# A change to a kernel

A Trainium2 kernel in raw Bass. Each change is traced through the code before it is run; then its result is given, and at the end why.

## The inputs

From the reference program:

~~~python
kernel_name = 'mk_flamingo_gated_d2_seqx_r4_fb84e5'
~~~

The reference program's inputs, by name, type and shape:

~~~text
x: float32 [16, 100, 512]
ctx_512: float32 [16, 361, 128]
g_xattn: float32 [2]
g_ffn: float32 [2]
L0_xattn_Wq: float32 [2048, 512]
L0_xattn_w_kc_q: float32 [16, 128, 384]
L0_xattn_w_kc_kv: float32 [16, 128, 128]
L0_xattn_W_qr: float32 [16, 384, 64]
L0_xattn_W_kr: float32 [16, 128, 64]
L0_xattn_Wo: float32 [512, 2048]
L0_ffn_w_gate: float32 [2048, 512]
L0_ffn_w_up: float32 [2048, 512]
L0_ffn_w_down: float32 [512, 2048]
L1_xattn_Wq: float32 [512, 512]
L1_xattn_Wkv_expand: float32 [1024, 128]
L1_xattn_Wout: float32 [512, 512]
L1_ffn_Wr: float32 [512, 7]
L1_ffn_br: float32 [7]
L1_ffn_gate_bias: float32 [7]
L1_ffn_Wup: float32 [7, 512, 512]
L1_ffn_bup: float32 [7, 512]
L1_ffn_Wgate: float32 [7, 512, 512]
L1_ffn_bgate: float32 [7, 512]
L1_ffn_Wdown: float32 [7, 512, 512]
L1_ffn_bdown: float32 [7, 512]
L1_ffn_Wsu: float32 [512, 512]
L1_ffn_bsu: float32 [512]
L1_ffn_Wsg: float32 [512, 512]
L1_ffn_bsg: float32 [512]
L1_ffn_Wsd: float32 [512, 512]
L1_ffn_bsd: float32 [512]
~~~

## The kernel

This version passes the check below. Parts that the changes do not touch are left out, as marked.

~~~python
from contextlib import ExitStack
import concourse.bass as bass
from concourse import mybir
from concourse.alu_op_type import AluOpType as ALU
F32 = mybir.dt.float32
F32R = mybir.dt.float32r
BF16 = mybir.dt.bfloat16
ACT = mybir.ActivationFunctionType
AX = mybir.AxisListType
B, S, D = 16, 100, 512
L, DC = 361, 128
LE = L + L % 2
KC = D // 128
EPS = 1e-5
H0, DK, CQ, R = 16, 128, 384, 64
PAIRS = H0 // 2
CB = CQ // 128
LC, LCN = 121, 3
HB = B // 2
# ... lines 20 to 36 left out
        self.rstd = self.sbuf("rstd", [S, B])
        self.nmr = self.sbuf("minus_mean_rstd", [S, B])
        self.stats = self.sbuf("bn_stats", [S, B, 6])
        self.std = self.sbuf("std", [S, B])
        self.ps = ctx.enter_context(nc.psum_tensor("banks", [128, 8, 512], F32))
# ... lines 42 to 56 left out
        self.rstd = core.sem(tag + "_rstd")
# ... lines 58 to 84 left out
def latent_attention(core, half, x_in, ctx_in, g_x, g_f, w_pack, rope_q, rope_k, first):
    nc, ps = core.nc, core.ps
# ... lines 87 to 89 left out
    with ExitStack() as own:
# ... lines 91 to 114 left out
        raw = flat[0:LC, 0:HB * LCN * DC].rearrange("p (b c d) -> p b c d", b=HB, c=LCN)
        trigk = wts[1][0:LC, 0:2 * LCN * DC].rearrange("p (t c d) -> p t c d", t=2, c=LCN)
        turned = wts[1][0:LC, 2 * LCN * DC:4 * LCN * DC].rearrange("p (i c d) -> p i c d", i=2, c=LCN)
        xn = [wts[1][0:S, 4 * LCN * DC + i * D:4 * LCN * DC + (i + 1) * D] for i in range(2)]
        ns = NormSems(core, tag)
# ... lines 120 to 122 left out
        turn, kv_roped = sem("turn"), sem("kv_roped")
        kv_t, kv_high, kv_low = sem("kv_transposed"), sem("kv_high"), sem("kv_low")
        normed, x_t, x_high, x_low = sem("normed"), sem("x_transposed"), sem("x_high"), sem("x_low")
# ... lines 126 to 130 left out
        with nc.Block() as block:
# ... lines 132 to 166 left out
            def _(pool):
# ... lines 168 to 179 left out
                pool.wait_ge(tabs, 32 if not first else 64)
                pool.wait_ge(kv_loaded, 16 * LCN)
                half_d = DC // 2
                for i in range(HB):
                    t = turned[:, i % 2]
                    pool.tensor_tensor(kv[:, i], raw[:, i], trigk[:, 0], ALU.mult).then_inc(turn, 1)
                    pool.tensor_tensor(t[:, :, 0:half_d], raw[:, i, :, half_d:DC],
                                       trigk[:, 1, :, 0:half_d], ALU.mult).then_inc(turn, 1)
                    pool.tensor_tensor(t[:, :, half_d:DC], raw[:, i, :, 0:half_d],
                                       trigk[:, 1, :, half_d:DC], ALU.mult).then_inc(turn, 1)
                    pool.wait_ge(turn, 3 * (i + 1))
                    pool.tensor_tensor(kv[:, i], kv[:, i], t, ALU.add).then_inc(kv_roped, 1)
            def low_parts(dve, i):
                dve.wait_ge(x_high, i + 1)
                dve.tensor_tensor(xtl[:, :, i * S:(i + 1) * S],
                                  ps[:, i % 2, 0:KC * S].rearrange("p (k s) -> p k s", k=KC),
                                  xth[:, :, i * S:(i + 1) * S].bitcast(F32), ALU.subtract).then_inc(x_low, 1)
                dve.wait_ge(kv_high, i + 1)
                dve.tensor_tensor(kvl[:, i, 0:L], ps[:, 2 + i % 2, 0:L], kvh[:, i, 0:L].bitcast(F32),
                                  ALU.subtract).then_inc(kv_low, 1)
            @block.vector
            def _(dve):
                if first:
                    dve.wait_ge(x_loaded, 16)
                norm_stats_dve(dve, core, ns, tiles)
                for i, t in enumerate(tiles):
                    if i >= 2:
                        dve.wait_ge(x_t, i - 1)
                    dve.tensor_scalar(xn[i % 2], core.x[:, t, :], core.rstd[:, t:t + 1],
                                      core.nmr[:, t:t + 1], ALU.mult, ALU.add).then_inc(normed, 1)
                    if i >= 1:
                        low_parts(dve, i - 1)
                for k, (w, high, low) in enumerate(parts0):
                    dve.wait_ge(w_high, k + 1)
                    dve.tensor_tensor(low, w, high.bitcast(F32), ALU.subtract).then_inc(w_split, 1)
                low_parts(dve, HB - 1)
            @block.tensor
            def _(pe):
                if first:
                    pe.wait_ge(ident_zero, 2)
                for i in range(HB):
# ... lines 221 to 223 left out
                    for k in range(KC):
                        mm = pe.transpose(ps[:, i % 2, k * S:(k + 1) * S], xn[i % 2][:, k * 128:(k + 1) * 128],
                                          core.ident[0:S, 0:S])
                    mm.then_inc(x_t, 1)
# ... lines 228 to 265 left out
        with nc.Block() as block:
            @block.sync
            def _(sp):
                sp.dma_start(wts[1][:], w_pack[1]).then_inc(w_in[1], 16)
                with sp.Fori(1, PAIRS // 2) as i:
                    for par in range(2):
                        n = i * 2 + par
                        sp.wait_ge(k_psum, (n - 1) * UNITS)
                        sp.dma_start(wts[par][:], w_pack[n]).then_inc(w_in[par], 16)
            @block.gpsimd
            def _(pool):
                def split(n, i, par):
# ... lines 278 to 280 left out
                    pool.tensor_tensor(wqh[:].rearrange("p k c -> p (k c)"), w["q"],
                                       core.zero[:, 0:1].to_broadcast([128, KC * 256]), ALU.add).then_inc(w_high, 1)
                    pool.wait_ge(w_high, n * 2 + 1)
                    pool.tensor_tensor(wql[:].rearrange("p k c -> p (k c)"), w["q"],
                                       wqh[:].rearrange("p k c -> p (k c)").bitcast(F32),
                                       ALU.subtract).then_inc(w_split, 1)
                    pool.wait_ge(b_psum, n * UNITS * CB)
                    pool.tensor_tensor(wch[:], w["kc"], core.zero[:, 0:1].to_broadcast([128, 2 * CQ]),
                                       ALU.add).then_inc(w_high, 1)
                    pool.wait_ge(w_high, n * 2 + 2)
                    pool.tensor_tensor(wcl[:], w["kc"], wch[:].bitcast(F32),
                                       ALU.subtract).then_inc(w_split, 1)
# ... lines 293 to 297 left out
            def _(pe):
                def project(n, u, blocks=range(KC)):
                    run, h = u // 2, u % 2
                    if u >= 2 and 0 in blocks:
                        pe.wait_ge(a_low, n * UNITS + u - 1)
                    for k in blocks:
                        xs = slice(run * NT, (run + 1) * NT)
                        wc = slice(h * 128, (h + 1) * 128)
# ... lines 306 to 308 left out
                    if KC - 1 in blocks:
                        mm.then_inc(a_psum, 1)
                def widen(n, u, c):
                    h, k = u % 2, u * CB + c
                    if c == 0:
                        pe.wait_ge(a_low, n * UNITS + u + 1)
                    if k >= 2:
                        pe.wait_ge(b_done, (n * UNITS * CB + k - 1) * 2)
                    wc = slice(h * CQ + c * 128, h * CQ + (c + 1) * 128)
                    for j, (a, b) in enumerate(((wch, qh), (wch, ql), (wcl, qh))):
                        mm = pe.matmul(ps[:, B_BANKS[k % 2], 0:NT], a[:, wc], b[:, u % 2, :],
                                       start=(j == 0), stop=(j == 2))
                    mm.then_inc(b_psum, 1)
                def narrow(n, run, w, part, parts):
                    steps = [(v, c) for c in range(CB) for v in range(2)]
                    each = len(steps) // parts
                    if part == 0:
                        pe.wait_ge(b_done, (n * UNITS + 2 * run + 2) * CB * 2)
                    for j in range(part * each, (part + 1) * each):
                        v, c = steps[j]
                        for h in range(2):
                            mm = pe.matmul(ps[h * R:(h + 1) * R, C_BANKS[run], 0:NT], w["r"][:, v, c, h, :],
                                           roped[:, h, v, c, :], start=(j == 0), stop=(j == 2 * CB - 1),
                                           skip_group_check=True)
                        if j == 2 * CB - 1:
                            mm.then_inc(c_psum, 1)
                        elif run == 0 and v == 1:
                            mm.then_inc(c_block, 1)
# ... lines 337 to 344 left out
                def scores(n, j):
# ... lines 346 to 349 left out
                    qs = slice(b * S, (b + 1) * S)
# ... lines 351 to 388 left out
                def pair(n, i, par, last=False):
# ... lines 390 to 393 left out
                    widen(n, 0, 0)
                    widen(n, 0, 1)
                    project(n, 2, lo)
                    widen(n, 0, 2)
                    project(n, 2, hi)
                    widen(n, 1, 0)
                    widen(n, 1, 1)
                    project(n, 3, lo)
                    widen(n, 1, 2)
                    project(n, 3, hi)
                    widen(n, 2, 0)
                    widen(n, 2, 1)
                    narrow(n, 0, w, 0, 1)
                    widen(n, 2, 2)
                    wout(w, 0)
                    absorb(n, 0, w)
                    widen(n, 3, 0)
                    wout(w, 1)
                    for s in range(SLOTS):
                        if s < ITEMS:
                            scores(n, s)
                        if s in WIDEN_LAST:
                            widen(n, 3, 1 + WIDEN_LAST.index(s))
# ... lines 417 to 422 left out
                        if s in NARROW:
                            narrow(n, 1, w, NARROW.index(s), len(NARROW))
                        if 2 <= s < ITEMS + 2:
                            turn_probs(n, s - 2)
                        if s in AHEAD and not last:
# ... lines 428 to 434 left out
                pair(PAIRS - 1, PAIRS // 2 - 1, 1, last=True)
            @block.scalar
            def _(act):
# ... lines 438 to 450 left out
                def wout_high(n, h):
                    act.wait_ge(m_psum, n * 2 + h + 1)
                    act.activation(mh[:, h, :], ps[:, 4 + h, :], ACT.Copy,
                                   scale=core.gates[:, 0:1]).then_inc(m_high, 1)
                def pair(n, last=False, early=True):
# ... lines 456 to 462 left out
                    for s in range(SLOTS):
                        if s < ITEMS:
# ... lines 465 to 467 left out
                            act.activation(prob[:, s % 4, 0:L], ps[0:S, s % 2, 0:L], ACT.Exp,
                                           bias=nmax[:, s % 4:s % 4 + 1],
                                           accum_out=sums[:, s % 4:s % 4 + 1]).then_inc(s_exp, 1)
# ... lines 471 to 492 left out
                        if s in AHEAD and not last:
# ... lines 494 to 500 left out
                pair(PAIRS - 1, last=True, early=False)
            @block.vector
            def _(dve):
                def low(n, u):
                    dve.wait_ge(a_high, n * UNITS + u + 1)
                    dve.tensor_tensor(ql[:, u % 2, :], ps[:, u % 2, 0:NT], qh[:, u % 2, :].bitcast(F32),
                                      ALU.subtract).then_inc(a_low, 1)
                def rope(n, u, c):
# ... lines 509 to 515 left out
                    for v in range(2):
                        dve.tensor_tensor(
# ... lines 518 to 520 left out
                            ALU.mult).then_inc(b_done, 1)
                def qk_low(n, run, h):
                    dve.wait_ge(k_high, n * UNITS + 2 * run + h + 1)
                    rs = slice(run * NT, (run + 1) * NT)
                    dve.tensor_tensor(kl[:, h, rs], ps[:, K_BANKS[run][h], 0:NT],
                                      kh[:, h, rs].bitcast(F32), ALU.subtract).then_inc(k_low, 1)
                def wout_low(n, h):
                    dve.wait_ge(m_high, n * 2 + h + 1)
                    dve.scalar_tensor_tensor(out=ml[:, h, :], in0=ps[:, 4 + h, :],
                                             scalar=core.gates[:, 0:1], in1=mh[:, h, :].bitcast(F32),
                                             op0=ALU.mult, op1=ALU.subtract).then_inc(m_low, 1)
                def pair(n, last=False):
# ... lines 533 to 545 left out
                    for s in range(SLOTS):
                        if s < ITEMS:
                            dve.wait_ge(s_psum, n * ITEMS + s + 1)
                            dve.tensor_reduce(nmax[:, s % 4:s % 4 + 1], ps[0:S, s % 2, 0:L], AX.X, ALU.max,
                                              negate=True).then_inc(s_max, 1)
                        if 1 <= s < ITEMS + 1:
                            j = s - 1
                            dve.wait_ge(s_exp, n * ITEMS + j + 1)
                            dve.reciprocal(rsum[:, j % 4:j % 4 + 1], sums[:, j % 4:j % 4 + 1]).then_inc(s_rec, 1)
                            dve.wait_ge(s_rec, n * ITEMS + j + 1)
                            dve.tensor_scalar(prob[:, j % 4, 0:L], prob[:, j % 4, 0:L],
                                              rsum[:, j % 4:j % 4 + 1], None, ALU.mult).then_inc(s_norm, 1)
                        if s in WIDEN_LAST:
                            rope(n, 3, 1 + WIDEN_LAST.index(s))
                        if s in (MIX - 2, MIX - 1):
                            wout_low(n, s - MIX + 2)
                        if s in (ABSORB + 1, ABSORB + 2):
                            qk_low(n, 1, s - ABSORB - 1)
                        if s in range(MIX, MIX + ITEMS, 2):
                            b = (s - MIX) // 2
                            dve.wait_ge(v_high, n * HB + b + 1)
                            dve.tensor_tensor(cl[:, b % 2, :, :].rearrange("p h s -> p (h s)"),
                                              ps[:, V_BANK, 0:2 * S],
                                              ch[:, b % 2, :, :].rearrange("p h s -> p (h s)").bitcast(F32),
                                              ALU.subtract).then_inc(v_low, 1)
                        if s in range(OUT, OUT + ITEMS, 2):
                            b = (s - OUT) // 2
                            dve.wait_ge(o_psum, n * HB + b + 1)
                            x = core.x[:, b0 + b, :]
                            dve.tensor_tensor(x, x, ps[0:S, O_BANK, :], ALU.add).then_inc(o_add, 1)
                        if s in AHEAD and not last:
                            low(n + 1, AHEAD.index(s))
                low(0, 0)
                low(0, 1)
                with dve.Fori(0, PAIRS // 2 - 1) as i:
                    for par in range(2):
                        pair(i * 2 + par)
                pair(PAIRS - 2)
                pair(PAIRS - 1, last=True)
DI = 2048
IC = DI // 128
NC = DI // 512
ROUND = 12582912.0
W_COUNT = float(DI * D)
def quantised_ffn(core, w_ffn):
    nc, ps = core.nc, core.ps
    tag = "qf_"
    GATE, UP, DOWN = range(3)
    with ExitStack() as own:
        def sb(name, shape, dt=F32):
            return core.sbuf(tag + name, shape, dt, own)
        def sem(name):
            return core.sem(tag + name)
        raw = sb("raw_weights", [128, 2, KC * DI])
        wq = sb("sign_weights", [128, 3, KC * DI], BF16)
        xqt = sb("x_quant_t", [128, KC, B * S], BF16)
        wsum, wscale, winv = sb("w_abs_sums", [128, 3]), sb("w_scale", [128, 3]), sb("w_inverse", [128, 3])
        ones = sb("ones", [128, 128])
        identb = sb("identity_bf16", [128, 128], BF16)
        rnd = sb("rounder", [128, 1])
        xmax, xscale, xinv = sb("x_max", [S, B]), sb("x_scale", [S, B]), sb("x_inverse", [S, B])
        gscale, uscale = sb("gate_scale", [S, B]), sb("up_scale", [S, B])
        hmax, hscale, hinv = sb("h_max", [S, 2]), sb("h_scale", [S, 2]), sb("h_inverse", [S, 2])
        oscale = sb("out_scale", [S, 2])
        dscale = sb("down_scale", [128, 1])
# ... lines 611 to 618 stand in the diff
        w_abs, w_tot, w_inv, w_small = sem("w_abs"), sem("w_total"), sem("w_inv"), sem("w_small")
        w_up, w_clip, w_done = sem("w_scaled"), sem("w_clipped"), sem("w_done")
        n_done, n_max, n_small, n_mul, n_q = sem("normed"), sem("x_absmax"), sem("x_small"), sem("x_scaled"), sem("x_quant")
        x_t, x_done = sem("x_transposed"), sem("x_t_out")
        scales = sem("scales")
        def psb(t):
            return ps[:, t % 2, :].bitcast(BF16)[:, 0:KC * S].rearrange("p (k s) -> p k s", k=KC)
# ... lines 626 to 656 stand in the diff
                small = [0]
                def chain(ins):
                    small[0] += 1
                    ins.then_inc(w_small, 1)
                    dve.wait_ge(w_small, small[0])
                def inverse(m):
                    dve.wait_ge(w_tot, m + 1)
                    chain(dve.tensor_scalar(wscale[:, m:m + 1], ps[:, 5 + m, 0:1], 1.0 / W_COUNT, EPS,
# ... lines 665 to 709 stand in the diff
                                  ALU.mult).then_inc(scales, 1)
# ... lines 711 to 730 stand in the diff
        t_psum, t_out = sem("h_t_psum"), sem("h_t_out")
        o_psum, o_add = sem("out_psum"), sem("out_added")
        def pst(half):
            return ps[:, 4 + half, :].bitcast(BF16)[:, 0:IC // 2 * S].rearrange("p (k s) -> p k s", k=IC // 2)
# ... lines 735 to 742 stand in the diff
                            for k in range(KC):
                                mm = pe.matmul(ps[0:S, bank + c % 2, :], xqt[:, k, bass.ds(t * S, S)],
# ... lines 745 to 751 stand in the diff
                            pe.wait_ge(t_out, t * 2 + half - 1)
                        for k in range(IC // 2):
                            i = half * (IC // 2) + k
# ... lines 755 to 772 stand in the diff
                def own_scale(t, par):
                    act.copy(gs[:, par:par + 1], gscale[:, bass.ds(t, 1)]).then_inc(gs_ready, 1)
                def widen(t, par, c):
                    act.wait_ge(gs_ready, t + 1)
                    act.wait_ge(g_psum, t * NC + c + 1)
                    act.activation(h[:, par, c * 512:(c + 1) * 512], ps[0:S, c % 2, :], ACT.Silu,
                                   scale=gs[:, par:par + 1]).then_inc(g_out, 1)
                def turn(t, par):
# ... lines 781 to 801 stand in the diff
                    for c in range(NC):
                        cs = slice(c * 512, (c + 1) * 512)
                        dve.wait_ge(u_psum, t * NC + c + 1)
                        dve.wait_ge(g_out, t * NC + c + 1)
                        dve.scalar_tensor_tensor(out=h[:, par, cs], in0=ps[0:S, 2 + c % 2, :],
                                                 scalar=uscale[:, bass.ds(t, 1)], in1=h[:, par, cs],
                                                 op0=ALU.mult, op1=ALU.mult).then_inc(u_out, 1)
                def quantise(t, par):
                    k = slice(par, par + 1)
                    dve.wait_ge(u_out, t * NC + NC)
                    dve.tensor_reduce(hmax[:, k], h[:, par, :], AX.X, ALU.max,
                                      apply_absolute_value=True).then_inc(h_max, 1)
                    dve.wait_ge(h_max, t + 1)
                    dve.tensor_scalar(hscale[:, k], hmax[:, k], 1.0 / 127.0, EPS,
                                      ALU.mult, ALU.add).then_inc(h_small, 1)
                    dve.wait_ge(h_small, t * 3 + 1)
                    dve.reciprocal(hinv[:, k], hscale[:, k]).then_inc(h_small, 1)
                    dve.tensor_scalar(oscale[:, k], hscale[:, k], dscale[0:S, 0:1], None,
                                      ALU.mult).then_inc(h_small, 1)
                    dve.wait_ge(h_small, t * 3 + 3)
                    dve.tensor_scalar(h[:, par, :], h[:, par, :], hinv[:, k], ROUND,
                                      ALU.mult, ALU.add).then_inc(h_mul, 1)
                    dve.wait_ge(h_mul, t + 1)
                    dve.tensor_scalar(hq[:, par, :], h[:, par, :], ROUND, 127.0,
                                      ALU.subtract, ALU.min).then_inc(h_q, 1)
                def add(t, par):
                    dve.wait_ge(o_psum, t + 1)
                    x = core.x[:, bass.ds(t, 1), :].rearrange("p t d -> p (t d)")
                    dve.scalar_tensor_tensor(out=x, in0=ps[0:S, 6 + par, :], scalar=oscale[:, par:par + 1],
                                             in1=x, op0=ALU.mult, op1=ALU.add).then_inc(o_add, 1)
                widen(0, 0)
                quantise(0, 0)
                widen(1, 1)
                quantise(1, 1)
                with dve.Fori(0, B // 2 - 1) as i:
                    for par in range(2):
                        t = i * 2 + par
                        widen(t + 2, par)
                        add(t, par)
                        quantise(t + 2, par)
                add(B - 2, 0)
                add(B - 1, 1)
H1 = 16
HD = D // H1
HPB = 128 // HD
A_Q, A_O, A_K, A_V = 0, KC * D, 2 * KC * D, 2 * KC * D + D
A_ALL = A_V + D
FAR = -3.0e38
def causal_attention(core, ctx_in, w_att):
    nc, ps = core.nc, core.ps
    tag = "ca_"
    with ExitStack() as own:
# ... lines 854 to 858 left out
        wqh, wql = sb("wq_high", [128, KC, D], F32R), sb("wq_low", [128, KC, D], F32R)
        woh, wol = sb("wo_high", [128, KC, D], F32R), sb("wo_low", [128, KC, D], F32R)
        lat = sb("latents", [S, B, DC])
        xn = sb("xn", [S, 2, D])
# ... lines 863 to 867 left out
        v = sb("values", [S, 2, D])
# ... lines 869 to 873 left out
        ns = NormSems(core, tag)
        w_in, l_in, mask_zero, consts = sem("weights_in"), sem("latents_in"), sem("mask_zero"), sem("consts")
        w_high, w_low = sem("weights_high"), sem("weights_low")
        normed, x_t, x_high, x_low = sem("normed"), sem("x_transposed"), sem("x_high"), sem("x_low")
# ... lines 878 to 888 left out
        with nc.Block() as block:
            @block.sync
            def _(sp):
                sp.dma_start(w[:], w_att).then_inc(w_in, 16)
                sp.dma_start(lat[:], ctx_in[:, 0:S, :].rearrange("b p d -> p b d")).then_inc(l_in, 16)
# ... lines 894 to 901 left out
            def _(act):
                norm_stats_act(act, core, ns, range(B))
            @block.vector
            def _(dve):
                norm_stats_dve(dve, core, ns, range(B))
                dve.wait_ge(w_in, 16)
                for k, (high, low, at) in enumerate(((wqh, wql, A_Q), (woh, wol, A_O))):
                    hv, lv = (a[:].rearrange("p k d -> p (k d)") for a in (high, low))
                    dve.tensor_copy(hv, w[:, at:at + KC * D]).then_inc(w_high, 1)
                    dve.wait_ge(w_high, k + 1)
                    dve.tensor_tensor(lv, w[:, at:at + KC * D], hv.bitcast(F32), ALU.subtract).then_inc(w_low, 1)
                dve.wait_ge(l_in, 16)
        with nc.Block() as block:
            @block.tensor
            def _(pe):
# ... lines 917 to 928 left out
                def turn(g, j):
                    pe.wait_ge(s_norm, g * ITEMS + j + 1)
                    if j >= 2:
                        pe.wait_ge(t_out, g * ITEMS + j - 1)
                    for h in range(HPB):
                        mm = pe.transpose(ps[0:S, 2 + j % 2, h * S:(h + 1) * S], p[:, j % 4, h, :],
                                          core.ident[0:S, 0:S])
                    mm.then_inc(t_psum, 1)
# ... lines 937 to 955 left out
                with pe.Fori(0, B // GB) as g:
                    for t in range(GB):
# ... lines 958 to 960 left out
                        for k in range(KC):
                            mm = pe.transpose(ps[:, t % 2, k * S:(k + 1) * S], xn[:, t % 2, k * 128:(k + 1) * 128],
                                              core.ident[0:S, 0:S])
                        mm.then_inc(x_t, 1)
# ... lines 965 to 985 left out
                    for s in range(SLOTS):
# ... lines 987 to 990 left out
                        if 3 <= s < ITEMS + 3:
                            turn(g, s - 3)
# ... lines 993 to 997 left out
            def _(act):
                with act.Fori(0, B // GB) as g:
                    for t in range(GB):
                        act.wait_ge(x_t, g * GB + t + 1)
# ... lines 1002 to 1005 left out
                    for c in range(KC):
                        act.wait_ge(q_psum, g * KC + c + 1)
                        act.activation(qt[:, c].rearrange("p b s -> p (b s)"), ps[:, 4 + c % 2, 0:NT], ACT.Copy,
                                       scale=float(HD) ** -0.5).then_inc(q_out, 1)
                    for c in range(KC):
                        act.wait_ge(k_psum, g * KC + c + 1)
                        for h in range(HPB):
                            hp = slice(h * HD, (h + 1) * HD)
                            act.copy(kt[hp, :, c, h, :],
                                     ps[hp, c % 2, 0:NT].rearrange("p (b s) -> p b s", b=GB)).then_inc(k_out, 1)
                    for s in range(SLOTS):
# ... lines 1017 to 1028 left out
                        if s >= PV_AT and (s - PV_AT) % KC == 0:
# ... lines 1030 to 1033 left out
                            act.activation(oh[:, b % 2].rearrange("p c s -> p (c s)"), ps[:, 5, 0:KC * S],
                                           ACT.Copy, scale=core.gates[:, 1:2]).then_inc(m_high, 1)
            @block.gpsimd
            def _(pool):
                with pool.Fori(0, B // GB) as g:
                    for s in range(ITEMS + 2):
                        if s >= 2:
                            k = (s - 2) % 4
                            pool.wait_ge(s_rec, g * ITEMS + s - 1)
                            pool.tensor_tensor(p[:, k], p[:, k], rs[:, k].unsqueeze(2).to_broadcast([S, HPB, S]),
                                               ALU.mult).then_inc(s_norm, 1)
                        if s < ITEMS:
                            k = s % 4
                            pool.wait_ge(s_max, g * ITEMS + s + 1)
                            pool.tensor_tensor(p[:, k], p[:, k], mx[:, k].unsqueeze(2).to_broadcast([S, HPB, S]),
                                               ALU.subtract).then_inc(s_sub, 1)
            @block.vector
            def _(dve):
                with dve.Fori(0, B // GB) as g:
                    for t in range(GB):
                        if t >= 2:
                            dve.wait_ge(x_t, g * GB + t - 1)
                        at = g * GB + t
                        dve.tensor_scalar(xn[:, t % 2, :], core.x[:, bass.ds(at, 1), :].rearrange("p t d -> p (t d)"),
                                          core.rstd[:, bass.ds(at, 1)], core.nmr[:, bass.ds(at, 1)],
                                          ALU.mult, ALU.add).then_inc(normed, 1)
                        if t == 0:
                            dve.tensor_copy(lats[:], lat[:, bass.ds(g * GB, GB), :]).then_inc(l_now, 1)
                        if t >= 1:
                            dve.wait_ge(x_high, g * GB + t)
                            dve.tensor_tensor(xtl[:, :, (t - 1) * S:t * S],
                                              ps[:, (t - 1) % 2, 0:KC * S].rearrange("p (k s) -> p k s", k=KC),
                                              xth[:, :, (t - 1) * S:t * S].bitcast(F32), ALU.subtract).then_inc(x_low, 1)
                    dve.wait_ge(x_high, g * GB + GB)
                    dve.tensor_tensor(xtl[:, :, (GB - 1) * S:],
                                      ps[:, (GB - 1) % 2, 0:KC * S].rearrange("p (k s) -> p k s", k=KC),
                                      xth[:, :, (GB - 1) * S:].bitcast(F32), ALU.subtract).then_inc(x_low, 1)
                    for s in range(SLOTS):
                        if 2 <= s < ITEMS + 2:
# ... lines 1073 to 1075 left out
                            dve.tensor_reduce(sm[:, k], p[:, k], AX.X, ALU.add).then_inc(s_sum, 1)
                            dve.wait_ge(s_sum, g * ITEMS + j + 1)
                            dve.reciprocal(rs[:, k], sm[:, k]).then_inc(s_rec, 1)
                        if s < ITEMS:
                            k = s % 4
                            dve.wait_ge(s_psum, g * ITEMS + s + 1)
                            dve.tensor_tensor(p[:, k], ps[0:S, s % 2, 0:NT].rearrange("p (h s) -> p h s", h=HPB),
                                              mask[:].unsqueeze(1).to_broadcast([S, HPB, S]),
                                              ALU.add).then_inc(s_mask, 1)
                            dve.wait_ge(s_mask, g * ITEMS + s + 1)
                            dve.tensor_reduce(mx[:, k], p[:, k], AX.X, ALU.max).then_inc(s_max, 1)
# ... lines 1087 to 1090 left out
                        if s >= PV_AT and (s - PV_AT) % KC == 0:
                            b = (s - PV_AT) // KC
                            dve.wait_ge(m_high, g * GB + b + 1)
                            dve.scalar_tensor_tensor(out=ol[:, b % 2].rearrange("p c s -> p (c s)"),
                                                     in0=ps[:, 5, 0:KC * S], scalar=core.gates[:, 1:2],
                                                     in1=oh[:, b % 2].rearrange("p c s -> p (c s)").bitcast(F32),
                                                     op0=ALU.mult, op1=ALU.subtract).then_inc(m_low, 1)
                        if s >= OUT_AT and (s - OUT_AT) % KC == 0:
# ... lines 1099 to 1101 left out
                            dve.tensor_tensor(x, x, ps[0:S, 6 + b % 2, :], ALU.add).then_inc(o_add, 1)
E = 7
EA = E + 1
MATS = 3
UP, GATE, DOWN = range(MATS)
def expert_ffn(core, w_exp, b_exp, b_down, w_router, b_router, order):
    nc, ps = core.nc, core.ps
    tag = "ex_"
    with ExitStack() as own:
# ... lines 1111 to 1115 left out
        raw = sb("raw_weights", [128, MATS, KC * D])
        wh, wl = sb("weights_high", [128, MATS, KC * D], F32R), sb("weights_low", [128, MATS, KC * D], F32R)
        bias, bias_now = sb("biases", [128, EA, 2, KC]), sb("biases_now", [128, 2, KC])
# ... lines 1119 to 1124 left out
        xn = [flat[0:S, i * D:(i + 1) * D] for i in range(2)]
        sgf, gmf = sg[:].rearrange("p k n -> p (k n)"), gm[:].rearrange("p k n -> p (k n)")
        bd = gmf[0:EA, 0:D]
# ... lines 1128 to 1133 left out
        one, two, hit = sb("first", [S, B, E]), sb("second", [S, B, E]), sb("hit", [S, B, E])
        top = sb("top", [S, B])
        ns = NormSems(core, tag)
# ... lines 1137 to 1139 left out
        normed, x_t, x_high, x_low = sem("normed"), sem("x_transposed"), sem("x_high"), sem("x_low")
# ... lines 1141 to 1147 left out
        def load(sp, e, m):
            sp.dma_start(raw[:, m, :], w_exp[e, m]).then_inc(w_in[m], 16)
        with nc.Block() as block:
            @block.sync
            def _(sp):
                for dst, src in ((wr, w_router), (bias[:], b_exp), (bd, b_down),
                                 (br[:].rearrange("p a e -> p (a e)"), b_router.rearrange("(o a) e -> o (a e)", o=1).to_broadcast([S, 2 * E])),
                                 (seq[:], order.rearrange("(o e) -> o e", o=1).to_broadcast([S, E]))):
                    sp.dma_start(dst, src).then_inc(small_in, 16)
                for m in range(MATS):
                    load(sp, 0, m)
            @block.scalar
            def _(act):
                norm_stats_act(act, core, ns, range(B))
                for t in range(B):
                    act.wait_ge(x_t, t + 1)
# ... lines 1164 to 1172 left out
            def _(dve):
                norm_stats_dve(dve, core, ns, range(B))
                for t in range(B):
                    if t >= 2:
                        dve.wait_ge(x_t, t - 1)
                    dve.tensor_scalar(xn[t % 2], core.x[:, t, :], core.rstd[:, t:t + 1],
                                      core.nmr[:, t:t + 1], ALU.mult, ALU.add).then_inc(normed, 1)
                    if t >= 1:
                        dve.wait_ge(x_high, t)
                        dve.tensor_tensor(xtl[:, :, (t - 1) * S:t * S],
                                          ps[:, (t - 1) % 2, 0:KC * S].rearrange("p (k s) -> p k s", k=KC),
                                          xth[:, :, (t - 1) * S:t * S].bitcast(F32), ALU.subtract).then_inc(x_low, 1)
                    if t == 1:
# ... lines 1186 to 1188 left out
                        dve.tensor_tensor(wrl[:], wr, wrh[:].bitcast(F32), ALU.subtract).then_inc(r_split, 1)
                dve.wait_ge(x_high, B)
                dve.tensor_tensor(xtl[:, :, (B - 1) * S:],
                                  ps[:, (B - 1) % 2, 0:KC * S].rearrange("p (k s) -> p k s", k=KC),
                                  xth[:, :, (B - 1) * S:].bitcast(F32), ALU.subtract).then_inc(x_low, 1)
# ... lines 1194 to 1202 left out
                step(dve.tensor_tensor(logit[:], ps[0:S, 2, 0:B * EA].rearrange("p (t e) -> p t e", t=B)[:, :, 0:E],
                                       br[:, 0, :].unsqueeze(1).to_broadcast(wide), ALU.add))
                step(dve.tensor_tensor(biased[:], logit[:], br[:, 1, :].unsqueeze(1).to_broadcast(wide), ALU.add))
                for which in (one, two):
                    step(dve.tensor_reduce(top[:], biased[:], AX.X, ALU.max))
# ... lines 1208 to 1217 left out
                dve.tensor_tensor(hit[:], logit[:], tops, ALU.subtract).then_inc(d_exp, 1)
# ... lines 1219 to 1223 left out
                dve.tensor_tensor(pg[:, :, 0:E], hit[:], tops, ALU.mult).then_inc(pg_done, 1)
                dve.tensor_scalar(pg[:, :, E:EA], pg[:, :, E:EA], core.gates[0:S, 3:4], None,
                                  ALU.mult).then_inc(pg_done, 1)
                for t in range(B):
                    dve.wait_ge(b_psum, t + 1)
                    dve.tensor_tensor(core.x[:, t, :], core.x[:, t, :], ps[0:S, 4 + t % 4, :],
                                      ALU.add).then_inc(b_add, 1)
# ... lines 1231 to 1266 left out
        with nc.Block() as block:
# ... lines 1268 to 1317 left out
            def _(act):
# ... lines 1319 to 1321 left out
                def expert(e, last=False):
                    for r in range(RUNS):
# ... lines 1324 to 1326 left out
                        for c in range(KC):
                            act.wait_ge(u_psum, base + c + 1)
                            act.activation(uh[:, c, :], ps[:, c % 2, 0:NT], ACT.Identity,
                                           bias=bias_now[:, UP, c:c + 1]).then_inc(u_high, 1)
# ... lines 1331 to 1334 left out
                        for c in range(KC + 1):
                            if c < KC:
# ... lines 1337 to 1339 left out
                                act.activation(sg[:, c % 2, :], ps[:, 2 + c % 2, 0:NT], ACT.Silu,
                                               bias=bias_now[:, GATE, c:c + 1]).then_inc(g_silu, 1)
# ... lines 1342 to 1417 left out
        core = Core(nc, ctx)
# ... lines 1419 to 1432 left out
def layouts(np, inputs):
    a = {k: np.asarray(v) for k, v in inputs.items()}
    arrays = {k: np.ascontiguousarray(a[k]) for k in ("x", "ctx_512", "g_xattn", "g_ffn")}
    wq = a["L0_xattn_Wq"].reshape(PAIRS, 256, KC, 128).transpose(0, 3, 2, 1).reshape(PAIRS, 128, -1)
# ... lines 1437 to 1457 left out
    blocks = lambda w: w.reshape(-1, 128, w.shape[1]).transpose(1, 0, 2).reshape(128, -1)
# ... lines 1459 to 1465 left out
    bias = np.stack([np.concatenate([a["L1_ffn_" + n], a["L1_ffn_" + m][None]], 0)
# ... lines 1467 to 1486 left out
~~~

## The check

Each version is built for the chip and then run in the instruction-level simulator with its race detector on. The run must end, and the outputs must be finite and agree with the reference within bounds. A version can fail by a data race, a semaphore race, a deadlock, NaN or inf, wrong values, a read of memory that it has not written, or a refusal by the build. The simulator fills memory that was never written with NaN and refuses most reads of bytes that still belong to an earlier tile.

## Change 1, to the kernel above

~~~diff
--- before.py
+++ after.py
@@ -611,8 +611,10 @@
         h = sb("hidden", [S, 2, DI])
         hq = sb("hidden_quant", [S, 2, DI], BF16)
         hqt = sb("hidden_quant_t", [128, 2, IC, S], BF16)
-        xn = [h[:, i, 0:D] for i in range(2)]
-        xq = [hq[:, i, 0:D] for i in range(2)]
+        XG = DI // D
+        xn = [h[:, i, :].rearrange("p (t d) -> p t d", t=XG) for i in range(2)]
+        xq = [hq[:, i, :].rearrange("p (t d) -> p t d", t=XG) for i in range(2)]
+        HALF = KC * DI // 2
         ns = NormSems(core, tag)
         loaded = [sem(f"w_loaded{i}") for i in range(3)]
         consts = sem("consts")
@@ -626,31 +628,55 @@
         with nc.Block() as block:
             @block.sync
             def _(sp):
-                for m in range(3):
-                    if m == 2:
-                        sp.wait_ge(w_done, 1)
-                    sp.dma_start(raw[:, m % 2, :], w_ffn[m]).then_inc(loaded[m], 16)
+                for m in range(2):
+                    sp.dma_start(raw[:, m, :], w_ffn[m]).then_inc(loaded[m], 16)
+                for p in range(2):
+                    sp.wait_ge(w_done, p + 1)
+                    hs = slice(p * HALF, (p + 1) * HALF)
+                    sp.dma_start(raw[:, 0, hs], w_ffn[2][:, hs]).then_inc(loaded[2], 16)
             @block.gpsimd
             def _(pool):
                 pool.memset(ones[:], 1.0).then_inc(consts, 1)
                 pool.memset(rnd[:], ROUND).then_inc(consts, 1)
                 pool.tensor_copy(identb[:], core.ident[:]).then_inc(consts, 1)
+                pool.wait_ge(ns.rstd, 6)
+                for g in range(B // XG):
+                    if g >= 2:
+                        pool.wait_ge(n_q, g - 1)
+                    for k in range(XG):
+                        t = g * XG + k
+                        pool.tensor_scalar(xn[g % 2][:, k, :], core.x[:, t, :], core.rstd[:, t:t + 1],
+                                           core.nmr[:, t:t + 1], ALU.mult, ALU.add).then_inc(n_done, 1)
             @block.scalar
             def _(act):
                 norm_stats_act(act, core, ns, range(B))
                 act.wait_ge(consts, 3)
-                for m in range(2):
-                    act.wait_ge(loaded[m], 16)
-                    act.activation(wq[:, m, :], raw[:, m, :], ACT.Abs,
+                def weight_sum(m):
+                    act.wait_ge(loaded[m], 16 * (1 + m // 2))
+                    act.activation(wq[:, m, :], raw[:, m % 2, :], ACT.Abs,
                                    accum_out=wsum[:, m:m + 1]).then_inc(w_abs, 1)
-                for m in range(3):
+                def weight_round(m):
                     act.wait_ge(w_inv, m + 1)
-                    act.activation(raw[:, m % 2, :], raw[:, m % 2, :], ACT.Identity, bias=rnd[:, 0:1],
-                                   scale=winv[:, m:m + 1]).then_inc(w_up, 1)
-                    if m == 0:
-                        act.wait_ge(loaded[2], 16)
-                        act.activation(wq[:, 2, :], raw[:, 0, :], ACT.Abs,
-                                       accum_out=wsum[:, 2:3]).then_inc(w_abs, 1)
+                    for p in range(2):
+                        hs = slice(p * HALF, (p + 1) * HALF)
+                        act.activation(raw[:, m % 2, hs], raw[:, m % 2, hs], ACT.Identity, bias=rnd[:, 0:1],
+                                       scale=winv[:, m:m + 1]).then_inc(w_up, 1)
+                def x_round(g):
+                    act.wait_ge(n_small, 2 * g + 2)
+                    for k in range(XG):
+                        t = g * XG + k
+                        act.activation(xn[g % 2][:, k, :], xn[g % 2][:, k, :], ACT.Identity,
+                                       bias=rnd[0:S, 0:1], scale=xinv[:, t:t + 1]).then_inc(n_mul, 1)
+                weight_sum(0)
+                weight_round(0)
+                x_round(0)
+                x_round(1)
+                weight_sum(1)
+                weight_round(1)
+                x_round(2)
+                x_round(3)
+                weight_sum(2)
+                weight_round(2)
             @block.vector
             def _(dve):
                 norm_stats_dve(dve, core, ns, range(B))
@@ -665,45 +691,52 @@
                                             ALU.mult, ALU.add))
                     dve.reciprocal(winv[:, m:m + 1], wscale[:, m:m + 1]).then_inc(w_inv, 1)
                 def quantise(m):
-                    dve.wait_ge(w_up, m + 1)
-                    dve.tensor_scalar(raw[:, m % 2, :], raw[:, m % 2, :], ROUND - 1.0, ROUND + 1.0,
-                                      ALU.max, ALU.min).then_inc(w_clip, 1)
-                    dve.wait_ge(w_clip, m + 1)
-                    dve.tensor_scalar(wq[:, m, :], raw[:, m % 2, :], ROUND, None,
-                                      ALU.subtract).then_inc(w_done, 1)
+                    for p in range(2):
+                        hs, k = slice(p * HALF, (p + 1) * HALF), 2 * m + p + 1
+                        dve.wait_ge(w_up, k)
+                        dve.tensor_scalar(raw[:, m % 2, hs], raw[:, m % 2, hs], ROUND - 1.0, ROUND + 1.0,
+                                          ALU.max, ALU.min).then_inc(w_clip, 1)
+                        dve.wait_ge(w_clip, k)
+                        dve.tensor_scalar(wq[:, m, hs], raw[:, m % 2, hs], ROUND, None,
+                                          ALU.subtract).then_inc(w_done, 1)
+                def x_scales(g):
+                    gt = slice(g * XG, (g + 1) * XG)
+                    dve.wait_ge(n_done, (g + 1) * XG)
+                    dve.tensor_reduce(xmax[:, gt], xn[g % 2], AX.X, ALU.max,
+                                      apply_absolute_value=True).then_inc(n_max, 1)
+                    dve.wait_ge(n_max, g + 1)
+                    dve.tensor_scalar(xscale[:, gt], xmax[:, gt], 1.0 / 127.0, EPS,
+                                      ALU.mult, ALU.add).then_inc(n_small, 1)
+                    dve.wait_ge(n_small, 2 * g + 1)
+                    dve.reciprocal(xinv[:, gt], xscale[:, gt]).then_inc(n_small, 1)
+                def x_quantise(g):
+                    dve.wait_ge(n_mul, (g + 1) * XG)
+                    if g >= 2:
+                        dve.wait_ge(x_t, (g - 1) * XG)
+                    dve.tensor_scalar(xq[g % 2], xn[g % 2], ROUND, 127.0,
+                                      ALU.subtract, ALU.min).then_inc(n_q, 1)
+                def x_turned(g):
+                    for t in range(g * XG, (g + 1) * XG):
+                        dve.wait_ge(x_t, t + 1)
+                        dve.tensor_copy(xqt[:, :, t * S:(t + 1) * S], psb(t)).then_inc(x_done, 1)
+                x_scales(0)
+                x_scales(1)
                 inverse(0)
+                quantise(0)
+                x_quantise(0)
+                x_quantise(1)
+                x_turned(0)
+                x_turned(1)
                 inverse(1)
-                quantise(0)
-                for t in range(B):
-                    k = t % 2
-                    if t >= 2:
-                        dve.wait_ge(n_mul, t - 1)
-                    dve.tensor_scalar(xn[k], core.x[:, t, :], core.rstd[:, t:t + 1],
-                                      core.nmr[:, t:t + 1], ALU.mult, ALU.add).then_inc(n_done, 1)
-                    dve.wait_ge(n_done, t + 1)
-                    dve.tensor_reduce(xmax[:, t:t + 1], xn[k], AX.X, ALU.max,
-                                      apply_absolute_value=True).then_inc(n_max, 1)
-                    dve.wait_ge(n_max, t + 1)
-                    dve.tensor_scalar(xscale[:, t:t + 1], xmax[:, t:t + 1], 1.0 / 127.0, EPS,
-                                      ALU.mult, ALU.add).then_inc(n_small, 1)
-                    dve.wait_ge(n_small, 2 * t + 1)
-                    dve.reciprocal(xinv[:, t:t + 1], xscale[:, t:t + 1]).then_inc(n_small, 1)
-                    dve.wait_ge(n_small, 2 * t + 2)
-                    dve.tensor_scalar(xn[k], xn[k], xinv[:, t:t + 1], ROUND, ALU.mult, ALU.add).then_inc(n_mul, 1)
-                    dve.wait_ge(n_mul, t + 1)
-                    if t >= 2:
-                        dve.wait_ge(x_t, t - 1)
-                    dve.tensor_scalar(xq[k], xn[k], ROUND, 127.0, ALU.subtract, ALU.min).then_inc(n_q, 1)
-                    if t >= 1:
-                        dve.wait_ge(x_t, t)
-                        dve.tensor_copy(xqt[:, :, (t - 1) * S:t * S], psb(t - 1)).then_inc(x_done, 1)
-                    if t == 4:
-                        inverse(2)
-                        quantise(1)
-                    if t == 12:
-                        quantise(2)
-                dve.wait_ge(x_t, B)
-                dve.tensor_copy(xqt[:, :, (B - 1) * S:], psb(B - 1)).then_inc(x_done, 1)
+                x_scales(2)
+                x_scales(3)
+                quantise(1)
+                x_quantise(2)
+                x_quantise(3)
+                x_turned(2)
+                x_turned(3)
+                inverse(2)
+                quantise(2)
                 dve.tensor_scalar(gscale[:], xscale[:], wscale[0:S, GATE:GATE + 1], None, ALU.mult).then_inc(scales, 1)
                 dve.tensor_scalar(uscale[:], xscale[:], wscale[0:S, UP:UP + 1], None, ALU.mult).then_inc(scales, 1)
                 dve.tensor_scalar(dscale[:], wscale[:, DOWN:DOWN + 1], core.gates[:, 2:3], None,
@@ -711,20 +744,25 @@
             @block.tensor
             def _(pe):
                 pe.wait_ge(consts, 3)
-                for m in range(2):
+                def total(m):
                     pe.wait_ge(w_abs, m + 1)
                     pe.matmul(ps[:, 5 + m, 0:1], ones[:], wsum[:, m:m + 1], start=True, stop=True).then_inc(w_tot, 1)
-                for t in range(B):
-                    pe.wait_ge(n_q, t + 1)
-                    if t >= 2:
-                        pe.wait_ge(x_done, t - 1)
-                    for k in range(KC):
-                        mm = pe.transpose(psb(t)[:, k, :], xq[t % 2][:, k * 128:(k + 1) * 128],
-                                          identb[0:S, 0:S])
-                    mm.then_inc(x_t, 1)
-                    if t == 3:
-                        pe.wait_ge(w_abs, 3)
-                        pe.matmul(ps[:, 7, 0:1], ones[:], wsum[:, 2:3], start=True, stop=True).then_inc(w_tot, 1)
+                def turn_x(g):
+                    pe.wait_ge(n_q, g + 1)
+                    for t in range(g * XG, (g + 1) * XG):
+                        if t >= 2:
+                            pe.wait_ge(x_done, t - 1)
+                        for k in range(KC):
+                            mm = pe.transpose(psb(t)[:, k, :], xq[g % 2][:, t % XG, k * 128:(k + 1) * 128],
+                                              identb[0:S, 0:S])
+                        mm.then_inc(x_t, 1)
+                total(0)
+                turn_x(0)
+                turn_x(1)
+                total(1)
+                turn_x(2)
+                turn_x(3)
+                total(2)
         gs, gs_ready = sb("gate_scale_of_tile", [S, 2]), sem("gate_scale_ready")
         g_psum, u_psum, g_out, u_out = sem("gate_psum"), sem("up_psum"), sem("gate_out"), sem("up_out")
         h_max, h_small, h_mul, h_q = sem("h_absmax"), sem("h_small"), sem("h_scaled"), sem("h_quant")
@@ -735,8 +773,8 @@
         with nc.Block() as block:
             @block.tensor
             def _(pe):
-                def widen(t, first=False):
-                    for c in range(NC):
+                def widen(t, blocks=range(NC), first=False):
+                    for c in blocks:
                         for m, bank, psum, read in ((GATE, 0, g_psum, g_out), (UP, 2, u_psum, u_out)):
                             if c >= 2 or not first:
                                 pe.wait_ge(read, t * NC + c - 1)
@@ -745,7 +783,7 @@
                                                wq[:, m, k * DI + c * 512:k * DI + (c + 1) * 512],
                                                start=(k == 0), stop=(k == KC - 1))
                             mm.then_inc(psum, 1)
-                def narrow(t, par, first=False):
+                def turn(t, par, first=False):
                     pe.wait_ge(h_q, t + 1)
                     for half in range(2):
                         if not first:
@@ -755,18 +793,23 @@
                             mm = pe.transpose(pst(half)[:, k, :], hq[:, par, i * 128:(i + 1) * 128],
                                               identb[0:S, 0:S])
                         mm.then_inc(t_psum, 1)
+                def narrow(t, par):
                     pe.wait_ge(t_out, t * 2 + 2)
                     for i in range(IC):
                         mm = pe.matmul(ps[0:S, 6 + par, :], hqt[:, par, i, :], wq[:, DOWN, i * D:(i + 1) * D],
                                        start=(i == 0), stop=(i == IC - 1))
                     mm.then_inc(o_psum, 1)
-                widen(0, True)
-                widen(1)
-                narrow(0, 0, True)
+                def tile(t, par, first=False):
+                    widen(t, range(NC - 1))
+                    turn(t - 1, 1 - par, first)
+                    widen(t, range(NC - 1, NC))
+                    narrow(t - 1, 1 - par)
+                widen(0, first=True)
+                tile(1, 1, True)
                 with pe.Fori(0, B // 2 - 1) as i:
                     for par in range(2):
-                        widen(i * 2 + par + 2)
-                        narrow(i * 2 + par + 1, 1 - par)
+                        tile(i * 2 + par + 2, par)
+                turn(B - 1, 1)
                 narrow(B - 1, 1)
             @block.scalar
             def _(act):
@@ -781,21 +824,20 @@
                     for half in range(2):
                         act.wait_ge(t_psum, t * 2 + half + 1)
                         act.copy(hqt[:, par, half * (IC // 2):(half + 1) * (IC // 2), :], pst(half)).then_inc(t_out, 1)
-                def tile(t, par, last=False):
-                    turn(t, par)
-                    if not last:
-                        own_scale(t + 2, par)
-                        for c in range(NC):
-                            widen(t + 2, par, c)
-                for t in range(2):
-                    own_scale(t, t)
-                    for c in range(NC):
-                        widen(t, t, c)
+                def tile(t, par):
+                    own_scale(t, par)
+                    for c in range(NC - 1):
+                        widen(t, par, c)
+                    turn(t - 1, 1 - par)
+                    widen(t, par, NC - 1)
+                own_scale(0, 0)
+                for c in range(NC):
+                    widen(0, 0, c)
+                tile(1, 1)
                 with act.Fori(0, B // 2 - 1) as i:
                     for par in range(2):
-                        tile(i * 2 + par, par)
-                for t in (B - 2, B - 1):
-                    tile(t, t % 2, True)
+                        tile(i * 2 + par + 2, par)
+                turn(B - 1, 1)
             @block.vector
             def _(dve):
                 def widen(t, par):
~~~

### Trace

1. The diff in order.
 - `xn`, `xq` become [S, 4, 512] views of `h` and `hq` (XG = 2048/512 = 4); HALF = 4*2048/2 = 4096.
 - sync: `w_ffn[2]` arrives as two half loads, each after `w_done` p+1; both increment `loaded[2]`.
 - gpsimd: takes over the normalisation, waiting on `ns.rstd` and `n_q`, incrementing `n_done`.
 - scalar: `weight_sum`, `weight_round` by halves, and `x_round`, which increments `n_mul`.
 - vector: `quantise` by halves, `x_scales`, `x_quantise` and `x_turned` by groups of 4 tiles.
 - tensor, first block: `total` and `turn_x`; banks 0, 1, 5 to 7.
 - second block, tensor: `narrow` split into `turn` and `narrow`, with the turn between blocks 2 and 3 of the next tile's `widen`.
 - second block, scalar: the same interleaving.

2. Does the half load overwrite live weights? For p = 0, sync waits `w_done` 1, incremented by the `wq[:, 0, hs]` subtraction that last reads raw half 0. The clip before it was waited by `w_clip` 1, and scalar's rounding by `w_up` 1. Half 1 has the same chain with 2. `weight_sum(2)` waits `16 * (1 + 2 // 2)` = 32, the full count of both loads, so sharing one semaphore is harmless. `raw[:, 1, :]` is not reloaded.

3. Weight counts: k = 2m+p+1 gives 1,2 / 3,4 / 5,6, and scalar increments `w_up` twice per matrix in the same order. `wq[:, m]` receives Abs values first; `w_abs`, `w_tot`, `w_inv` and `w_up` order that before the DVE overwrite. The count closes.

4. Is the Pool instruction legal and fed? `pool.tensor_scalar` has SBUF operands only and two fp32 [S, 1] scalars; no PSUM appears. `core.x` was finished by an earlier phase. `core.rstd` and `core.nmr` come from the norm helper, whose lines are left out, so the count behind `pool.wait_ge(ns.rstd, 6)` cannot be recomputed. The printed lines show no contradiction: the stats tensors are whole [S, B], and DVE used both scalars directly after the helper. This remains an open uncertainty rather than a finding.

5. Reuse of `xn`: Pool at g = 2 waits `n_q` 1, incremented by `x_quantise(0)`, the last reader of slot 0. That itself waited `n_mul` 4, so scalar's in-place rounding is over. g = 3 waits 2. `x_scales(g)` waits `n_done` 4, 8, 12, 16. `x_round(g)` waits `n_small` 2g+2, met only by the reciprocal of that group, since DVE makes all these increments in order. Pool's write reaches scalar through DVE's `n_done` wait and `n_small`.

6. Inside `x_scales`, `n_max` g+1 protects `xmax`, and `n_small` 2g+1 protects `xscale`. The Trainium skill's Vector engine page says a same-engine read-after-write needs a semaphore, and both are there. `xinv` is read by scalar only, after 2g+2. `rnd[0:S, 0:1]` is covered by `consts` 3. Scalar's affine is a single fused rounding, which can differ from two roundings only at a rounding boundary, a quantum of one in 127.

7. Reuse of `xq`: `x_quantise(2)` waits `x_t` 4, all transposes of group 0; group 3 waits 8. PE reads `xq[g % 2][:, t % XG, ...]` after `n_q` g+1. Banks: `psb(t)` alternates 0 and 1; tile t waits `x_done` t-1, the copy of t-2. For t = 4 that is 3, and for t = 15 it is 14. Totals write banks 5 to 7, each read by DVE only after `w_tot`.

8. Can the first block lock up? Pool groups 0 and 1 need only the stats. DVE does scales 0 and 1, then `inverse(0)`, which needs PE `total(0)` and scalar `weight_sum(0)`, both first in their queues. Scalar then rounds weights and x groups 0 and 1. DVE passes `quantise(0)` and both x quantisations, and PE turns tiles 0 to 7 while DVE drains them. `weight_sum(1)` and `total(1)` release `inverse(1)`. Groups 2 and 3 have been released by `n_q` 1 and 2, and `quantise(1)` gets `w_up` 3, 4. After tile 15, `total(2)` follows `weight_sum(2)`, whose loads needed only `quantise(0)`. `inverse(2)` then frees `weight_round(2)`. No cycle.

9. Second block, tile 1. PE `widen(1)` blocks 0, 1, 2 wait reads 3, 4, 5. Scalar does tile 0, then blocks 0 to 2 of tile 1; DVE does `widen(0)`, `quantise(0)`, then `widen(1)`. Read count 5 is DVE's first block of tile 1, already past `quantise(0)`. PE `turn(0)` gets `h_q` 1; scalar's `turn(0)` drains banks 4 and 5, then block 3. PE block 3 waits 6, which neither needs `turn(0)` nor blocks it. `narrow(0)` waits `t_out` 2. This advances.

10. Middle trip, t = 4: `widen` waits 15, 16, 17; `turn(3, 1)` waits `h_q` 4, and its halves wait `t_out` 5 and 6, exactly the drains of tile 2. Block 3 waits 18; `narrow(3)` waits 8. DVE does `widen(4)`, then `add(2)` on `o_psum` 3, made by `narrow(2)` in PE's tile 3, then `quantise(4)`. Last trip: i = 6, par = 1 gives t = 15, turning 14; then `turn(15)` and `narrow(15)` on PE, and `turn(15)` on scalar. The totals match.

11. Does scalar's moved `widen(t)` overwrite `h[:, par]` before `quantise(t-2)` has read it? The old code ran `turn(t-2)` directly ahead. The new tile t follows tile t-1, which contains `turn(t-2)`; its `t_psum` waits follow PE's `h_q` t-1 wait, after `quantise(t-2)`. The same step covers `gs[:, par]`.

12. `hq[:, par]`: `quantise(t)` follows `add(t-2)`, whose `o_psum` increment comes after `turn(t-2)` on PE; the TensorE page states that MATMULs start and complete in program order. `hqt[:, par]` is rewritten after `t_psum` of t, behind `narrow(t-2)` on PE. Bank 6+par is reopened by `narrow(t)` after `h_q` t+1, behind `add(t-2)`. Gate banks 0, 1 and up banks 2, 3 keep their read waits in the split blocks. All closed.

13. Forecast: the riskiest seen access is scalar's early write of `h[:, par]`, closed by `turn(t-2)` in the preceding tile. The residual doubt is the constant 6 against the left-out norm helper. Nothing printed leads to a fault, so a pass is expected.

Verdict before the run: it passes the check (chance of passing: 80 in 100).

### Result

The version passed the check.

## Why change 1 passed

A near version deadlocked:

~~~text
DeadlockException: Deadlock detected!
simulate(): machine quiescent with 39 timeline(s) still parked — deadlock:
  core 0 I-8029: parked on SemWait { wait: SyncWait { sync_type: semaphore, id: 110, ant_name: Some("qf_w_inv"), wait_mode: sem_ge_imm, wait_value: Some(3), wait_reg: None }, receive_overhead_ns: 8 }
  core 0 I-8169: parked on SemWait { wait: SyncWait { sync_type: semaphore, id: 109, ant_name: Some("qf_w_total"), wait_mode: sem_ge_imm, wait_value: Some(3), wait_reg: None }, receive_overhead_ns: 7 }
[cut]
~~~

From that version to this one:

~~~diff
--- before.py
+++ after.py
@@ -734,7 +734,7 @@
                 x_quantise(2)
                 x_quantise(3)
-                inverse(2)
                 x_turned(2)
                 x_turned(3)
+                inverse(2)
                 quantise(2)
                 dve.tensor_scalar(gscale[:], xscale[:], wscale[0:S, GATE:GATE + 1], None, ALU.mult).then_inc(scales, 1)
@@ -762,6 +762,6 @@
                 total(1)
                 turn_x(2)
+                turn_x(3)
                 total(2)
-                turn_x(3)
         gs, gs_ready = sb("gate_scale_of_tile", [S, 2]), sem("gate_scale_ready")
         g_psum, u_psum, g_out, u_out = sem("gate_psum"), sem("up_psum"), sem("gate_out"), sem("up_out")
~~~

The place that could most easily have broken is the queue order around matrix 2 in the first block. DVE's `inverse(2)` waits `w_tot` 3, which only PE's `total(2)` produces, and `total(2)` stands behind `turn_x(2)` on PE. In `turn_x(2)`, tile 10 waits `x_done` 9, which comes from the first copy in DVE's `x_turned(2)`.

The near version put `inverse(2)` before `x_turned(2)`. After `x_turned(1)`, `x_done` is 8, so PE can turn tiles 8 and 9 and then waits for 9. DVE waits for `w_tot` 3, which is behind PE's wait. The message shows `qf_w_total` parked at 3, which is `inverse(2)`, and `qf_w_inv` parked at 3, which is scalar's `weight_round(2)` behind it. PE's own wait is in the cut part, so `x_done` 9 is likely.

In this version `x_turned(2)` and `x_turned(3)` precede `inverse(2)`, so `x_done` reaches 16 without matrix 2. `total(2)` needs only `w_abs` 3, whose half loads need `w_done` 1 and 2. The DVE order is the decisive line; by the code, moving `turn_x(3)` alone would leave the cycle (not run). The rule, that an in-order queue must not wait for work queued behind its own later lines, comes from the code and the message.

On a chip. No chip run of this version is shown, and a pass in the simulator leaves that open.

The trace in hindsight. The forecast was right. Step 8 decided it: it followed the four queues and put `total(2)` "After tile 15". It left out the one fragile edge, `x_done` 9 for tile 10 against `inverse(2)`, so its "No cycle" is right but thinly shown; step 13 then named another access as riskiest.

One slip in step 8: "both first in their queues". Scalar runs `norm_stats_act` and `act.wait_ge(consts, 3)` before `weight_sum(0)`, and PE waits `consts` 3 before `total(0)`; neither wait closes a cycle.

Step 4 rested on the left-out norm helper; the pass settles the doubt about `ns.rstd` 6 for the simulator. The recounted values in steps 7, 9 and 10 hold.

To carry over. When a change reorders work over several in-order queues, check for each blocking wait that its producer's queue does not first need something queued after that wait, down to the two-bank `x_done` hand-back inside a group of four tiles.
